# A change to a kernel

A Trainium2 kernel in raw Bass. Each change is traced through the code before it is run; then its result is given, and at the end why.

## The inputs

From the reference program:

~~~python
kernel_name = 'mk_xattn_ffn_d2_seqx_r4_843b65'
~~~

The reference program's inputs, by name, type and shape:

~~~text
x: float32 [2, 512, 256]
ctx_1024: float32 [2, 1024, 256]
fside_Bx16xSxS2_0: float32 [2, 16, 512, 1024]
fside_SxS2_0: float32 [512, 1024]
mask_1x1xSxS2_bk1: bool [1, 1, 512, 1024]
mask_BxS2_bf0: bool [2, 1024]
L0_xattn_Wq: float32 [256, 256]
L0_xattn_bq: float32 [256]
L0_xattn_Wk: float32 [256, 256]
L0_xattn_bk: float32 [256]
L0_xattn_Wv: float32 [256, 256]
L0_xattn_bv: float32 [256]
L0_xattn_Wo: float32 [256, 256]
L0_xattn_bo: float32 [256]
L0_ffn_router_w: float32 [256, 8]
L0_ffn_w0_kernel: float32 [8, 256, 1368]
L0_ffn_w1_kernel: float32 [8, 256, 1368]
L0_ffn_wo_kernel: float32 [8, 1368, 256]
L1_xattn_Wq: float32 [256, 256]
L1_xattn_bq: float32 [256]
L1_xattn_Wk: float32 [256, 256]
L1_xattn_bk: float32 [256]
L1_xattn_Wv: float32 [256, 256]
L1_xattn_bv: float32 [256]
L1_xattn_Wo: float32 [256, 256]
L1_xattn_bo: float32 [256]
L1_ffn_conf_w: float32 [8, 256]
L1_ffn_conf_b: float32 [8]
L1_ffn_gate_w: float32 [8, 1024, 256]
L1_ffn_up_w: float32 [8, 1024, 256]
L1_ffn_down_w: float32 [8, 256, 1024]
L1_ffn_wealth: float32 [8]
~~~

## The kernel

This version passes the check below. Parts that the changes do not touch are left out, as marked.

~~~python
from contextlib import ExitStack, contextmanager
import concourse.bass as bass
from concourse import mybir
F32 = mybir.dt.float32
BF16 = mybir.dt.bfloat16
U8 = mybir.dt.uint8
U32 = mybir.dt.uint32
I32 = mybir.dt.int32
ALU = mybir.AluOpType
ACT = mybir.ActivationFunctionType
AX = mybir.AxisListType
P = 128
B, SQ, SK, D = 2, 512, 1024, 256
NH, DH = 16, 16
TOK = B * SQ
NT = TOK // P
DT = D // P
QT = SQ // P
KT = SK // P
HG = 4
# ... lines 21 to 27 stand in the diff
Q_PARTS = (0, 0, 1, 0, 2, 1)
STACK = 6 * DH
N_DMA = 12
PADROW = STACK
MROW = STACK + 1
ROWS = STACK + 4
AHEAD = 12
NU = NG * B
class Prog:
    def __init__(self, nc, t):
        self.nc, self.t, self.sems = nc, t, []
    def sem(self, name):
        s = self.nc.alloc_semaphore(name=name)
        self.sems.append(s)
        return s
# ... lines 43 to 51 left out
    def sb(self, ctx, name, shape, dt):
        return ctx.enter_context(self.nc.sbuf_tensor(name, shape, dt))
    def banks(self, ctx, name, n):
        return ctx.enter_context(self.nc.psum_tensor(name, [P, n, 512], F32))
class FirstLoads:
    def __init__(self, pr, c):
        self.pr = pr
# ... lines 59 to 64 left out
        self.w_in = [pr.sem(f"wkv_in{l}") for l in range(2)]
        self.ctx_in = [pr.sem(f"ctx_in{i}") for i in range(4)]
        self.id_zero, self.id_done = pr.sem("id_zero"), pr.sem("id_done")
    def tokens(self, sp):
        for i in range(2):
            half = slice(i * NT // 2, (i + 1) * NT // 2)
            sp.dma_start(self.pr.x[:, half], self.pr.t["x"].rearrange("(t p) d -> p t d", p=P)[:, half]
                         ).then_inc(self.x_in[i], 16)
    def context(self, sp):
        t = self.pr.t
        for l in range(2):
            sp.dma_start(self.wk[:, l], t[f"wkT{l}"].rearrange("(t p) n -> p t n", p=P)).then_inc(self.w_in[l], 16)
            sp.dma_start(self.bk[:, l], t[f"bk{l}"]).then_inc(self.w_in[l], 16)
# ... lines 78 to 82 left out
            sp.dma_start(self.wv[:, l], t[f"wvT{l}"].rearrange("(t p) n -> p t n", p=P)).then_inc(self.w_in[l], 16)
            sp.dma_start(self.bv[:, l], t[f"bv{l}"].partition_broadcast(P)).then_inc(self.w_in[l], 16)
    def identities(self, pool):
        pr, nc = self.pr, self.pr.nc
        nc.gpsimd.memset(pr.ident[:], 0.0).then_inc(self.id_zero, 1)
# ... lines 88 to 90 left out
        nc.gpsimd.affine_select(out=pr.ident[:], in_=pr.ident[:], compare_op=ALU.not_equal, fill=1.0,
                                base=0, pattern=[[-1, P]], channel_multiplier=1).then_inc(self.id_done, 1)
        nc.gpsimd.affine_select(out=pr.lower[:], in_=pr.lower[:], compare_op=ALU.is_gt, fill=0.0,
                                base=0, pattern=[[1, P]], channel_multiplier=-1).then_inc(self.id_done, 1)
        pool.wait_ge(self.id_done, 2)
        nc.gpsimd.tensor_copy(pr.ident_bf[:], pr.ident[:]).then_inc(self.id_done, 1)
        for p in range(3):
            blk = slice(32 * p, 32 * p + 32)
            pool.wait_ge(self.id_done, 3 + p)
            nc.gpsimd.tensor_copy(pr.ident3[blk], pr.ident[blk, blk]).then_inc(self.id_done, 1)
        pool.wait_ge(self.id_done, 6)
def passed(eng, step):
    eng.sem_inc(step, 1)
class RowPass:
    def __init__(self, pr, c, l, m, tag):
        self.pr, self.l, self.m = pr, l, m
        self.junk = pr.sb(c, f"junk{tag}", [P, 2, 512], F32)
        self.ps = pr.banks(c, f"s_ps{tag}", 2)
        self.ready, self.done = pr.sem(f"s_ready{tag}"), pr.sem(f"mx_done{tag}")
        self.step = pr.sem(f"row_step{tag}")
    def scores(self, pe, jobs):
        for u, j in jobs:
            i, b = divmod(u, B)
            h, half, qt = j // 8, j % 8 // 4, j % 4
            pe.wait_ge(self.done, u * 32 + j + 1)
            pe.matmul(self.ps[:, j % 2], stack(self.pr.Q[b], MROW, i % 2, h, slice(qt * P, (qt + 1) * P)),
                      stack(self.pr.K[b], MROW, i % 2, h, slice(half * 512, (half + 1) * 512)),
                      start=True, stop=True).then_inc(self.ready, 1)
    def maxima(self, dve, jobs):
        mx = self.m.mx
        for u, j in jobs:
            b = u % B
            h, half, qt = j // 8, j % 8 // 4, j % 4
            dve.wait_ge(self.ready, u * 32 + j + 1)
            first = -4 * BIG
            if half:
                dve.wait_ge(self.done, u * 32 + j + 1 - 4 + 2)
# ... lines 128 to 133 left out
def row_plan(before):
    after = [(u, j) for u in range(1, NU) for j in range(32)]
    plan = {(-1, 0): after[:before]}
    at = before
    for u in range(NU):
        for kt in range(KT):
# ... lines 140 to 143 left out
            at = max(at, n)
# ... lines 145 to 147 left out
def context_products(pr, m, f):
    nc, t = pr.nc, pr.t
    with pr.stage() as c:
        ctxT, wk, wv, bk, bv, w_in, ctx_in = f.ctxT, f.wk, f.wv, f.bk, f.bv, f.w_in, f.ctx_in
        full = pr.sb(c, "k_full", [P, 2, 512], F32)
        rest = pr.sb(c, "k_rest", [P, 2, 512], F32)
        parts = pr.sb(c, "k_parts", [P, 3, DT, B * SK], BF16)
# ... lines 155 to 300 left out
    def __init__(self, pr, c, tag, first=False):
        self.pr, self.tag, self.first = pr, tag, first
# ... lines 303 to 308 left out
        self.s_y, self.s_tr, self.s_yT = (pr.sem(f"{tag}_{x}") for x in ("y", "tr", "yT"))
    def vector(self, dve):
        nc, pr = self.pr.nc, self.pr
# ... lines 312 to 357 left out
def k_stack(pr, sp, l, i, b):
# ... lines 359 to 362 left out
def q_stack(pr, sp, l, i, b):
# ... lines 364 to 370 left out
        for X, rows, value in ((pr.K, slice(STACK, ROWS), 1.0), (pr.Q, slice(STACK, ROWS), 1.0),
                               (pr.K, slice(PADROW, PADROW + 1), 0.0)):
# ... lines 373 to 380 left out
def prepare_attention(pr, l, m, first=None):
    nc, t = pr.nc, pr.t
    with pr.stage() as c:
        norm = NormSteps(pr, c, f"an{l}", first=(l == 0))
# ... lines 385 to 387 left out
        full = pr.sb(c, f"q_full{l}", [P, 2, 512], F32)
        rest = pr.sb(c, f"q_rest{l}", [P, 2, 512], F32)
        parts = m.q_parts
# ... lines 391 to 398 left out
        w_in, m_in = pr.sem(f"wq_in{l}"), pr.sem(f"m_in{l}")
# ... lines 400 to 509 left out
        K, Q, V, load = pr.K, pr.Q, pr.V, pr.load[l]
# ... lines 511 to 522 left out
        pool_step, sp_step = (pr.sem(f"{x}_step{l}") for x in ("pool", "sp"))
# ... lines 524 to 758 left out
def project(pr, c, l, m):
# ... lines 760 to 766 left out
    y_ps = pr.banks(c, f"y_ps{l}", 2)
    o_ready, sum_done, rec_done, o_done = (pr.sem(f"{x}{l}") for x in ("o_ready", "sum_done", "rec_done", "o_done"))
    t_ready, t_done, y_ready, x_done = (pr.sem(f"{x}{l}") for x in ("t_ready", "t_done", "y_ready", "x_done"))
    with nc.Block() as block:
        @block.tensor
        def _(pe):
# ... lines 773 to 779 left out
            def back(i):
# ... lines 781 to 812 left out
        def _(dve):
            def add(i):
# ... lines 815 to 821 left out
            for i in range(NT):
                heads = o_ps[:, i % 3].rearrange("p (h r) -> p h r", h=NH)
# ... lines 824 to 855 left out
def attention_layer(pr, l):
    with pr.stage() as c:
        m = attention_memory(pr, c, l)
        if l == 0:
            with pr.stage() as c0:
                first = FirstLoads(pr, c0)
                m.q_parts = pr.sb(c0, "q_parts0", [P, 3, DT, TOK], BF16)
                prepare_attention(pr, 0, m, first)
                context_products(pr, m, first)
        else:
            m.q_parts = pr.sb(c, "q_parts1", [P, 3, DT, TOK], BF16)
            prepare_attention(pr, 1, m)
        m.out = pr.sb(c, f"o_all{l}", [P, NG, B, SQ], F32)
        attend(pr, l, m)
        project(pr, c, l, m)
def moe_capacity(pr):
    nc, t = pr.nc, pr.t
    HJ = [(j * P, min(P, H0 - j * P)) for j in range((H0 + P - 1) // P)]
    NJ = len(HJ)
    with pr.stage() as c:
# ... lines 876 to 880 left out
        w_in = [pr.sem(f"w_in{s}") for s in range(2)]
        def load_weights(sp, e, s):
            sp.dma_start(w0[s][:], t["w0"][e].rearrange("(t p) h -> p t h", p=P)).then_inc(w_in[s], 16)
            sp.dma_start(w1[s][:], t["w1"][e].rearrange("(t p) h -> p t h", p=P)).then_inc(w_in[s], 16)
            full = (NJ - 1) * P
            sp.dma_start(w2[s][:, 0:NJ - 1], t["w2"][e, 0:full].rearrange("(j p) m -> p j m", p=P)).then_inc(w_in[s], 16)
            sp.dma_start(w2[s][0:H0 - full, NJ - 1], t["w2"][e, full:H0]).then_inc(w_in[s], 16)
        with pr.stage() as c1:
            norm = NormSteps(pr, c1, "fn0")
# ... lines 890 to 895 left out
            spot = [pr.sb(c1, f"spot{k}", [P, NT, CAP], F32) for k in range(2)]
# ... lines 897 to 904 left out
            prod_done, comb_done, disp_done, ct_ready, ct_done, d_ready, d_done = (
                pr.sem(x) for x in ("amount_done", "comb_done", "disp_done", "ct_ready", "ct_done", "d_ready", "d_done"))
            with nc.Block() as block:
# ... lines 908 to 963 left out
                def _(dve):
                    v = nc.vector
                    count = [0]
                    def link(ins):
                        count[0] += 1
                        ins.then_inc(g_step, 1)
                        dve.wait_ge(g_step, count[0])
# ... lines 971 to 1008 left out
                    for g in range(NT + 2):
# ... lines 1010 to 1014 left out
                        if 1 <= g <= NT:
                            dve.wait_ge(prod_done, 2 * g)
                            v.tensor_tensor(comb[:, g - 1], comb[:, g - 1], disp[:, g - 1], ALU.add).then_inc(comb_done, 1)
# ... lines 1018 to 1031 left out
        y_ps = pr.banks(c, "moe_y_ps", 2)
        h_ready, gelu_done, hid_done, e_ready = (pr.sem(x) for x in ("h_ready", "gelu_done", "hid_done", "e_ready"))
        e_copied, ec_in, y_ready, y_done = (pr.sem(x) for x in ("e_copied", "ec_in", "my_ready", "my_done"))
        e_out = [pr.sem("e_out_first"), pr.sem("e_out_last")]
        with nc.Block() as block:
# ... lines 1037 to 1060 left out
            def _(pe):
                with pe.Fori(0, E0 // 2) as i:
                    for s in range(2):
                        e = i * 2 + s
                        pe.wait_ge(w_in[s], i * 64 + 64)
# ... lines 1066 to 1083 left out
                for g in range(NT):
# ... lines 1085 to 1089 left out
                    mm.then_inc(y_ready, 1)
# ... lines 1091 to 1102 left out
            def _(dve):
                nc.vector.memset(eout[:, :, :, 0:1], 0.0).then_inc(e_copied, 2)
                with dve.Fori(0, E0 // 2) as i:
                    for s in range(2):
                        e = i * 2 + s
                        for j, (h0, hn) in enumerate(HJ):
                            dve.wait_ge(gelu_done, e * NJ + j + 1)
                            nc.vector.tensor_tensor(hid[0:hn, j], act_out[0:hn, j % 4], h_ps[0:hn, j % 4, 256:512],
                                                    ALU.mult).then_inc(hid_done, 1)
                        dve.wait_ge(e_ready, e + 1)
                        nc.vector.tensor_copy(eout[:, bass.ds(e, 1)].rearrange("p o r m -> p (o r m)"),
                                              e_ps[:, s]).then_inc(e_copied, 1)
                for g in range(NT):
                    dve.wait_ge(y_ready, g + 1)
                    nc.vector.tensor_tensor(pr.x[:, g], pr.x[:, g], y_ps[:, g % 2, 0:D], ALU.add).then_inc(y_done, 1)
                    dve.wait_ge(y_done, g + 1)
                    nc.vector.bn_stats(pr.stats[:, g], pr.x[:, g])
# ... lines 1120 to 1133 stand in the diff
            sp.dma_start(wd[:, s], t["downT"][e].rearrange("(t p) d -> p t d", p=P)).then_inc(w_in[s], 16)
        with pr.stage() as c1:
            norm = NormSteps(pr, c1, "fn1")
            cw = pr.sb(c1, "conf_w", [P, DT, E1], F32)
            cb = pr.sb(c1, "conf_b", [P, E1], F32)
            wealth = pr.sb(c1, "wealth", [P, E1], F32)
            g3 = lambda name: pr.sb(c1, name, [P, NT, E1], F32)
            g2 = lambda name: pr.sb(c1, name, [P, NT], F32)
            g1 = lambda name: pr.sb(c1, name, [P, E1], F32)
            bids, tmp, chosen, rank, rest = g3("bids"), g3("bid_tmp"), g3("chosen"), g3("rank"), g3("bid_rest")
            both = lambda name: pr.sb(c1, name, [P, 2, NT, E1], F32)
# ... lines 1145 to 1163 stand in the diff
            c_in, y_out, iota_done, l_ready, z_done, sig_done = (
                pr.sem(x) for x in ("c_in", "y_out", "iota_done", "bl_ready", "z_done", "sig_done"))
            b_step, run_done, c_done, r_ready, diff_done, exp_done, hot_done, i_ready = (
                pr.sem(x) for x in ("b_step", "run_done", "c_done", "r_ready", "diff_done", "bexp_done", "hot_done", "i_ready"))
            with nc.Block() as block:
                @block.sync
                def _(sp):
# ... lines 1171 to 1186 stand in the diff
                    norm.pool(pool)
                @block.tensor
                def _(pe):
                    def logits(j):
                        pe.wait_ge(c_in, 48)
                        pe.wait_ge(norm.s_yT, j + 1)
                        for g in (2 * j, 2 * j + 1):
                            for k in range(DT):
                                mm = pe.matmul(rps[:, 0, g * E1:(g + 1) * E1], pr.yT[:, k, g * P:(g + 1) * P], cw[:, k],
                                               start=(k == 0), stop=(k == DT - 1))
                        mm.then_inc(l_ready, 1)
                    norm.tensor(pe, tps, logits)
                    pe.wait_ge(c_done, 1)
                    flat = chosen[:].rearrange("p g e -> p (g e)")
                    pe.matmul(rps[:, 1, 0:NT * E1], pr.lower[:], flat, start=True, stop=True)
# ... lines 1202 to 1215 stand in the diff
                    nc.scalar.activation(low[:], low[:], ACT.Exp).then_inc(exp_done, 1)
                @block.vector
                def _(dve):
                    v = nc.vector
                    n_links = [0]
                    def link(ins):
                        n_links[0] += 1
                        ins.then_inc(b_step, 1)
                        dve.wait_ge(b_step, n_links[0])
                    wide = lambda a: a.unsqueeze(2).broadcast_to([P, NT, E1])
                    by_e = lambda a: a.unsqueeze(1).broadcast_to([P, NT, E1])
                    def best(src, value, one_hot):
# ... lines 1228 to 1234 left out
                    v.tensor_tensor(bids[:], rps[:, 0, 0:NT * E1].rearrange("p (g e) -> p g e", g=NT), by_e(cb[:]),
                                    ALU.add).then_inc(z_done, 1)
# ... lines 1237 to 1244 left out
                    v.tensor_tensor(chosen[:], one[:, 0], one[:, 1], ALU.add).then_inc(c_done, 1)
                    v.tensor_tensor(low[:], top[1][:], top[0][:], ALU.subtract).then_inc(diff_done, 1)
# ... lines 1247 to 1249 left out
                    link(v.tensor_tensor(share[1][:], low[:], share[0][:], ALU.mult))
                    dve.wait_ge(r_ready, 1)
                    flat = lambda bank: rps[:, bank, 0:NT * E1].rearrange("p (g e) -> p g e", g=NT)
                    link(v.tensor_copy(total[:], flat(2)))
                    src = total
                    for i, step in enumerate((1, 2, 4)):
                        dst = run[i % 2]
                        v.tensor_copy(dst[:, 0:step], src[:, 0:step]).then_inc(run_done, 1)
                        v.tensor_tensor(dst[:, step:], src[:, step:], src[:, 0:NT - step], ALU.add).then_inc(run_done, 1)
                        dve.wait_ge(run_done, 2 * i + 2)
                        src = dst
# ... lines 1261 to 1480 stand in the diff
        pr.x = pr.sb(ctx, "x_tok", [P, NT, D], F32)
        pr.y = pr.sb(ctx, "y_tok", [P, NT, D], F32)
        pr.stats = pr.sb(ctx, "x_stats", [P, NT, 6], F32)
        pr.yT = pr.sb(ctx, "y_T", [P, DT, TOK], F32)
# ... lines 1485 to 1501 stand in the diff
    a = {k: np.asarray(x) for k, x in v.items()}
    T = lambda x: np.ascontiguousarray(np.swapaxes(x, -1, -2))
    flag = lambda x: np.ascontiguousarray(x).view(np.uint32)
    t = {
        "x": a["x"].reshape(TOK, D),
        "ctxT": T(a["ctx_1024"].reshape(B * SK, D)),
        "mask": flag(a["mask_1x1xSxS2_bk1"].reshape(SQ, SK)),
        "maskT": flag(T(a["mask_1x1xSxS2_bk1"].reshape(SQ, SK))),
# ... lines 1510 to 1524 left out
            t[f"b{n}{l}"] = a[f"L{l}_xattn_b{n}"]
    return {k: np.ascontiguousarray(x) for k, x in t.items()}
SCRATCH = {
    "k_scr": ([2, 3, D, B * SK], BF16),
    "q_scr": ([2, 3, D, TOK], BF16),
# ... lines 1530 to 1536 stand in the diff
    import concourse.bacc as bacc
    from concourse.bass_utils import run_bass_kernel_spmd
    nc = bacc.Bacc("TRN2", target_bir_lowering=False, num_devices=1)
    arrays = laid_out(inputs)
    t = {k: nc.dram_tensor(f"in_{k}", a.shape, mybir.dt.from_np(a.dtype), kind="ExternalInput").ap()
         for k, a in arrays.items()}
    t["out"] = nc.dram_tensor("out", [TOK, D], F32, kind="ExternalOutput").ap()
# ... lines 1544 to 1548 left out
~~~

## The check

Each version is built for the chip and then run in the instruction-level simulator with its race detector on. The run must end, and the outputs must be finite and agree with the reference within bounds. A version can fail by a data race, a semaphore race, a deadlock, NaN or inf, wrong values, a read of memory that it has not written, or a refusal by the build. The simulator fills memory that was never written with NaN and refuses most reads of bytes that still belong to an earlier tile.

## Change 1, to the kernel above

~~~diff
--- before.py
+++ after.py
@@ -21,7 +21,11 @@
 NG = NH // HG
 E0, H0, CAP = 8, 1368, 32
 E1, I1 = 8, 1024
-TILES = 2 * TOK // P + E1 - 1
+PART = 128
+QUADS = P // PART
+STEPS = (2 * TOK // PART + E1 - 1 + QUADS - 1) // QUADS
+PARTS = STEPS * QUADS
+NS = 4
 BIG = float(2.0 ** 100)
 EPS = 1e-5
 K_PARTS = (0, 1, 0, 2, 0, 1)
@@ -1120,14 +1124,14 @@
 def moe_top2(pr):
     nc, t = pr.nc, pr.t
     with pr.stage() as c:
-        wg = pr.sb(c, "wg", [P, 2, DT, I1], F32)
-        wu = pr.sb(c, "wu", [P, 2, DT, I1], F32)
-        wd = pr.sb(c, "wd", [P, 2, I1 // P, D], F32)
-        rows = pr.sb(c, "row_token", [P, TILES], U32)
-        slots = pr.sb(c, "token_row", [P, 2, NT], U32)
+        wg = pr.sb(c, "wg", [P, NS, DT, I1], F32)
+        wu = pr.sb(c, "wu", [P, NS, DT, I1], F32)
+        wd = pr.sb(c, "wd", [P, NS, I1 // P, D], F32)
+        rows = pr.sb(c, "row_token", [P, STEPS], U32)
+        dest = pr.sb(c, "row_dest", [P, STEPS], U32)
         share = [pr.sb(c, f"share{k}", [P, NT], F32) for k in range(2)]
-        table = pr.sb(c, "tile_table", [P, 2 * TILES + E1], I32)
-        w_in = [pr.sem(f"w1_in{s}") for s in range(2)]
+        table = pr.sb(c, "part_table", [P, PARTS + STEPS + E1], I32)
+        w_in = [pr.sem(f"w1_in{s}") for s in range(NS)]
         def load_weights(sp, e, s):
             sp.dma_start(wg[:, s], t["gateT"][e].rearrange("(t p) i -> p t i", p=P)).then_inc(w_in[s], 16)
             sp.dma_start(wu[:, s], t["upT"][e].rearrange("(t p) i -> p t i", p=P)).then_inc(w_in[s], 16)
@@ -1145,19 +1149,25 @@
             one, pick = both("one_hot"), both("pick")
             top, low = [g2("bid0"), g2("bid1")], g2("bid_low")
             k2 = lambda name: pr.sb(c1, name, [P, 2, NT], F32)
-            place, full, tile_no, slot_f, spot = (k2(x) for x in ("place_in", "full_tiles", "tile_no", "slot_f", "spot_in"))
+            full, slot_f, spot = (k2(x) for x in ("full_steps", "slot_f", "spot_in"))
             total, run = g3("tile_total"), [g3("run0"), g3("run1")]
-            tiles, start = g1("tiles"), g1("start")
+            parts, start, last = g1("parts"), g1("start"), g1("last_step")
             ends = [g1("end0"), g1("end1"), g1("end2")]
             high, low_t = g2("token_high"), g2("token_low")
-            steps = pr.sb(c1, "steps", [P, 8], F32)
-            big = pr.sb(c1, "compare", [P, TILES, 8], F32)
+            part_line = pr.sb(c1, "part_line", [P, TOK // PART], F32)
+            quad_line = pr.sb(c1, "quad_line", [P, STEPS], F32)
+            step_line = pr.sb(c1, "step_line", [P, STEPS], F32)
+            fills = pr.sb(c1, "fills", [P, E1, TOK // PART], F32)
+            spans = pr.sb(c1, "spans", [P, E1, STEPS], F32)
+            past = pr.sb(c1, "past", [P, PARTS, 7], F32)
+            over = pr.sb(c1, "over", [P, 2, NT, STEPS - 1], F32)
             line = pr.sb(c1, "line", [P, P], F32)
-            expert = pr.sb(c1, "expert_of", [P, TILES], F32)
-            odd = pr.sb(c1, "odd", [P, TILES], F32)
+            expert = pr.sb(c1, "expert_of", [P, PARTS], F32)
+            wrap = pr.sb(c1, "wrap", [P, PARTS], F32)
+            token_f = pr.sb(c1, "token_f", [P, 2, STEPS], F32)
             hot_row = pr.sb(c1, "hot_row", [P, 2 * NT, P], BF16)
-            hot_tile = pr.sb(c1, "hot_tile", [P, 2 * NT, TILES], F32)
-            hot_token = pr.sb(c1, "hot_token", [P, 2 * NT, 2, TILES], BF16)
+            hot_step = pr.sb(c1, "hot_step", [P, 2 * NT, STEPS], F32)
+            hot_token = pr.sb(c1, "hot_token", [P, 2 * NT, 3, STEPS], BF16)
             tps = pr.banks(c1, "gtr_ps", 2)
             rps = pr.banks(c1, "bid_ps", 3)
             ips = pr.banks(c1, "row_ps", 1)
@@ -1171,16 +1181,19 @@
                     sp.dma_start(cw[:], t["confT"].rearrange("(t p) e -> p t e", p=P)).then_inc(c_in, 16)
                     sp.dma_start(cb[:], t["conf_b"].partition_broadcast(P)).then_inc(c_in, 16)
                     sp.dma_start(wealth[:], t["wealth"].partition_broadcast(P)).then_inc(c_in, 16)
-                    load_weights(sp, 0, 0)
-                    load_weights(sp, 1, 1)
-                    sp.wait_ge(norm.s_y, NT)
-                    sp.dma_start(t["y_scr"].rearrange("(t p) d -> p t d", p=P), pr.y[:]).then_inc(y_out, 16)
+                    for e in range(NS):
+                        load_weights(sp, e, e)
                     sp.wait_ge(y_out, 16)
                 @block.gpsimd
                 def _(pool):
                     g = nc.gpsimd
                     loose = dict(allow_small_or_imprecise_dtypes=True)
-                    g.iota(steps[:], pattern=[[P, 8]], base=0, channel_multiplier=0, **loose).then_inc(iota_done, 1)
+                    g.iota(part_line[:], pattern=[[PART, TOK // PART]], base=0, channel_multiplier=0,
+                           **loose).then_inc(iota_done, 1)
+                    g.iota(quad_line[:], pattern=[[QUADS, STEPS]], base=0, channel_multiplier=0,
+                           **loose).then_inc(iota_done, 1)
+                    g.iota(step_line[:], pattern=[[P, STEPS]], base=0, channel_multiplier=0,
+                           **loose).then_inc(iota_done, 1)
                     g.iota(line[:], pattern=[[1, P]], base=0, channel_multiplier=0, **loose).then_inc(iota_done, 1)
                     g.iota(high[:], pattern=[[1, NT]], base=0, channel_multiplier=0, **loose).then_inc(iota_done, 1)
                     g.iota(low_t[:], pattern=[[0, NT]], base=0, channel_multiplier=1, **loose).then_inc(iota_done, 1)
@@ -1202,14 +1215,16 @@
                     pe.matmul(rps[:, 2, 0:NT * E1], pr.ones[:], flat, start=True, stop=True).then_inc(r_ready, 1)
                     for n in range(2 * NT):
                         if n % NT == 0:
-                            pe.wait_ge(hot_done, 3 * (n // NT + 1))
-                        mm = pe.matmul(ips[:, 0, 0:2 * TILES], hot_row[:, n],
+                            pe.wait_ge(hot_done, 4 * (n // NT + 1))
+                        mm = pe.matmul(ips[:, 0, 0:3 * STEPS], hot_row[:, n],
                                        hot_token[:, n].rearrange("p o t -> p (o t)"),
                                        start=(n == 0), stop=(n == 2 * NT - 1))
                     mm.then_inc(i_ready, 1)
                 @block.scalar
                 def _(act):
                     norm.scalar(act, tps)
+                    act.wait_ge(norm.s_y, NT)
+                    act.dma_start(t["y_scr"].rearrange("(t p) d -> p t d", p=P), pr.y[:]).then_inc(y_out, 16)
                     act.wait_ge(z_done, 1)
                     nc.scalar.activation(bids[:], bids[:], ACT.Sigmoid).then_inc(sig_done, 1)
                     act.wait_ge(diff_done, 1)
@@ -1261,220 +1276,232 @@
                     count = src[:, NT - 1]
                     link(v.tensor_tensor(rank[:], flat(1), src[:], ALU.add))
                     link(v.tensor_tensor(rank[:], rank[:], total[:], ALU.subtract))
-                    dve.wait_ge(iota_done, 4)
-                    grid = big[:, 0:E1]
-                    link(v.tensor_tensor(grid, count.unsqueeze(2).broadcast_to([P, E1, 8]),
-                                         steps[:].unsqueeze(1).broadcast_to([P, E1, 8]), ALU.is_gt))
-                    link(v.tensor_reduce(tiles[:], grid, AX.X, ALU.add))
-                    link(v.tensor_scalar(tiles[:], tiles[:], 1.0, None, ALU.max))
-                    src = tiles
+                    dve.wait_ge(iota_done, 6)
+                    link(v.tensor_tensor(fills[:], count.unsqueeze(2).broadcast_to([P, E1, TOK // PART]),
+                                         part_line[:].unsqueeze(1).broadcast_to([P, E1, TOK // PART]), ALU.is_gt))
+                    link(v.tensor_reduce(parts[:], fills[:], AX.X, ALU.add))
+                    link(v.tensor_scalar(parts[:], parts[:], 1.0, None, ALU.max))
+                    src = parts
                     for i, step in enumerate((1, 2, 4)):
                         end = ends[i]
                         v.tensor_copy(end[:, 0:step], src[:, 0:step]).then_inc(run_done, 1)
                         v.tensor_tensor(end[:, step:], src[:, step:], src[:, 0:E1 - step], ALU.add).then_inc(run_done, 1)
                         dve.wait_ge(run_done, 2 * i + 8)
                         src = end
-                    link(v.tensor_tensor(start[:], end[:], tiles[:], ALU.subtract))
-                    link(v.tensor_tensor(big[:, :, 0:7], end[:, 0:7].unsqueeze(1).broadcast_to([P, TILES, 7]),
-                                         line[:, 0:TILES].unsqueeze(2).broadcast_to([P, TILES, 7]), ALU.is_le))
-                    link(v.tensor_reduce(expert[:], big[:, :, 0:7], AX.X, ALU.add))
-                    link(v.tensor_tensor(big[:, :, 0:4], expert[:].unsqueeze(2).broadcast_to([P, TILES, 4]),
-                                         line[:, 1:8:2].unsqueeze(1).broadcast_to([P, TILES, 4]), ALU.is_equal))
-                    link(v.tensor_reduce(odd[:], big[:, :, 0:4], AX.X, ALU.add))
-                    link(v.tensor_copy(table[:, 0:TILES], odd[:]))
-                    link(v.tensor_scalar(table[:, TILES:2 * TILES], expert[:], 1.0, None, ALU.add))
-                    link(v.tensor_scalar(table[:, 2 * TILES:], end[:], 1.0, None, ALU.add))
-                    twice = lambda a: a.unsqueeze(1).broadcast_to([P, 2, NT, E1])
-                    link(v.tensor_tensor(pick[:], one[:], twice(rank[:]), ALU.mult))
-                    link(v.tensor_reduce(place[:], pick[:], AX.X, ALU.add))
-                    link(v.tensor_tensor(pick[:, :, :, 0:7], place[:].unsqueeze(3).broadcast_to([P, 2, NT, 7]),
-                                         steps[:, 1:8].unsqueeze(1).unsqueeze(1).broadcast_to([P, 2, NT, 7]), ALU.is_ge))
-                    link(v.tensor_reduce(full[:], pick[:, :, :, 0:7], AX.X, ALU.add))
-                    link(v.tensor_tensor(pick[:], one[:], start[:].unsqueeze(1).unsqueeze(1).broadcast_to([P, 2, NT, E1]),
-                                         ALU.mult))
-                    link(v.tensor_reduce(tile_no[:], pick[:], AX.X, ALU.add))
-                    link(v.scalar_tensor_tensor(out=slot_f[:], in0=tile_no[:], scalar=float(P), in1=place[:],
+                    link(v.tensor_tensor(start[:], end[:], parts[:], ALU.subtract))
+                    link(v.scalar_tensor_tensor(out=rank[:], in0=by_e(start[:]), scalar=float(PART), in1=rank[:],
                                                 op0=ALU.mult, op1=ALU.add))
-                    v.tensor_scalar(slots[:], slot_f[:], float(P), None, ALU.add)
-                    link(v.tensor_tensor(tile_no[:], tile_no[:], full[:], ALU.add))
-                    link(v.scalar_tensor_tensor(out=spot[:], in0=full[:], scalar=-float(P), in1=place[:],
+                    link(v.tensor_tensor(pick[:], one[:], rank[:].unsqueeze(1).broadcast_to([P, 2, NT, E1]), ALU.mult))
+                    link(v.tensor_reduce(slot_f[:], pick[:], AX.X, ALU.add))
+                    link(v.tensor_tensor(over[:], slot_f[:].unsqueeze(3).broadcast_to([P, 2, NT, STEPS - 1]),
+                                         step_line[:, 1:].unsqueeze(1).unsqueeze(1)
+                                         .broadcast_to([P, 2, NT, STEPS - 1]), ALU.is_ge))
+                    link(v.tensor_reduce(full[:], over[:], AX.X, ALU.add))
+                    link(v.scalar_tensor_tensor(out=spot[:], in0=full[:], scalar=-float(P), in1=slot_f[:],
                                                 op0=ALU.mult, op1=ALU.add))
                     for k in range(2):
                         mine = slice(k * NT, (k + 1) * NT)
-                        link(v.tensor_tensor(hot_tile[:, mine], tile_no[:, k].unsqueeze(2).broadcast_to([P, NT, TILES]),
-                                             line[:, 0:TILES].unsqueeze(1).broadcast_to([P, NT, TILES]), ALU.is_equal))
+                        link(v.tensor_tensor(hot_step[:, mine], full[:, k].unsqueeze(2).broadcast_to([P, NT, STEPS]),
+                                             line[:, 0:STEPS].unsqueeze(1).broadcast_to([P, NT, STEPS]), ALU.is_equal))
                         for o, x in enumerate((high, low_t)):
-                            v.tensor_tensor(hot_token[:, mine, o], hot_tile[:, mine],
-                                            x[:].unsqueeze(2).broadcast_to([P, NT, TILES]), ALU.mult).then_inc(hot_done, 1)
+                            v.tensor_tensor(hot_token[:, mine, o], hot_step[:, mine],
+                                            x[:].unsqueeze(2).broadcast_to([P, NT, STEPS]), ALU.mult).then_inc(hot_done, 1)
+                        v.tensor_scalar(hot_token[:, mine, 2], hot_step[:, mine], float(k + 1), None,
+                                        ALU.mult).then_inc(hot_done, 1)
                         v.tensor_tensor(hot_row[:, mine], spot[:, k].unsqueeze(2).broadcast_to([P, NT, P]),
                                         line[:].unsqueeze(1).broadcast_to([P, NT, P]), ALU.is_equal).then_inc(hot_done, 1)
+                    link(v.tensor_tensor(past[:], end[:, 0:7].unsqueeze(1).broadcast_to([P, PARTS, 7]),
+                                         line[:, 0:PARTS].unsqueeze(2).broadcast_to([P, PARTS, 7]), ALU.is_le))
+                    link(v.tensor_reduce(expert[:], past[:], AX.X, ALU.add))
+                    link(v.tensor_scalar(wrap[:], expert[:], float(NS), -float(NS), ALU.is_ge, ALU.mult))
+                    link(v.tensor_tensor(table[:, 0:PARTS], wrap[:], expert[:], ALU.add))
+                    link(v.tensor_scalar(table[:, PARTS:PARTS + STEPS], expert[:, QUADS - 1::QUADS], 1.0, None, ALU.add))
+                    link(v.tensor_tensor(spans[:], end[:].unsqueeze(2).broadcast_to([P, E1, STEPS]),
+                                         quad_line[:].unsqueeze(1).broadcast_to([P, E1, STEPS]), ALU.is_gt))
+                    link(v.tensor_reduce(last[:], spans[:], AX.X, ALU.add))
+                    link(v.tensor_copy(table[:, PARTS + STEPS:], last[:]))
                     dve.wait_ge(i_ready, 1)
-                    link(v.tensor_copy(odd[:], ips[:, 0, TILES:2 * TILES]))
-                    link(v.scalar_tensor_tensor(out=rows[:], in0=ips[:, 0, 0:TILES], scalar=float(P), in1=odd[:],
-                                                op0=ALU.mult, op1=ALU.add))
-        now = pr.sb(c, "rows_now", [P, 2], U32)
+                    link(v.tensor_copy(token_f[:, 0], ips[:, 0, STEPS:2 * STEPS]))
+                    link(v.scalar_tensor_tensor(out=token_f[:, 1], in0=ips[:, 0, 0:STEPS], scalar=float(P),
+                                                in1=token_f[:, 0], op0=ALU.mult, op1=ALU.add))
+                    link(v.tensor_copy(rows[:], token_f[:, 1]))
+                    link(v.scalar_tensor_tensor(out=dest[:], in0=ips[:, 0, 2 * STEPS:3 * STEPS], scalar=float(TOK),
+                                                in1=token_f[:, 1], op0=ALU.mult, op1=ALU.add))
         xg = pr.sb(c, "xg", [P, 2, D], F32)
-        xgT = pr.sb(c, "xg_T", [P, DT, P], F32)
+        xgT = pr.sb(c, "xg_T", [P, 2, DT, P], F32)
         silu = pr.sb(c, "silu", [P, 2, 512], F32)
         prod = pr.sb(c, "silu_up", [P, 2, 512], F32)
         prodT = pr.sb(c, "silu_up_T", [P, 8, P], F32)
-        y_all = pr.sb(c, "y_all", [P, TILES + 1, D], F32)
-        back = pr.sb(c, "y_back", [P, NT, 2, D], F32)
+        y_row = pr.sb(c, "y_rows", [P, 2, D], F32)
+        back = pr.sb(c, "y_back", [P, 2, NT, D], F32)
         gu_ps = pr.banks(c, "gu_ps", 4)
         tr_ps = pr.banks(c, "pt_ps", 2)
         xt_ps = pr.banks(c, "xt_ps", 1)
         y_ps = pr.banks(c, "y2_ps", 1)
         xg_in = [pr.sem(f"xg_in{s}") for s in range(2)]
-        ready, pool_step, now_done, xt_ready, xT_done = (
-            pr.sem(x) for x in ("weights_ready", "pool_step", "now_done", "xt_ready", "xT_done"))
-        g_ready, u_ready, silu_done, prod_done, tr_ready = (
-            pr.sem(x) for x in ("g_ready", "u_ready", "silu_done", "prod_done", "tr_ready"))
-        pT_done = [pr.sem("pT_done0"), pr.sem("pT_done1")]
-        y_ready, y_copied, y_sent, x_done = (pr.sem(x) for x in ("y2_ready", "y2_copied", "y2_sent", "x2_done"))
-        x_out, back_in = pr.sem("x_out"), [pr.sem(f"back_in{g}") for g in range(NT)]
-        def tiles_of(eng, tile):
-            with eng.Fori(0, TILES // 2) as i:
-                for s in range(2):
-                    tile(i * 2 + s, i, s, True)
-            tile(TILES - 1, TILES // 2, 0, False)
+        y_sent = [pr.sem(f"y_sent{s}") for s in range(2)]
+        ready, xt_ready, xT_done = (pr.sem(x) for x in ("weights_ready", "xt_ready", "xT_done"))
+        g_ready, u_ready, silu_done, prod_done = (pr.sem(x) for x in ("g_ready", "u_ready", "silu_done", "prod_done"))
+        tr_ready, pT_done = [pr.sem(f"tr_ready{h}") for h in range(2)], [pr.sem(f"pT_done{h}") for h in range(2)]
+        y_ready, y_copied, x_done, x_out = (pr.sem(x) for x in ("y2_ready", "y2_copied", "x2_done", "x_out"))
+        back_in = [pr.sem(f"back_in{n}") for n in range(4)]
+        HT = NT // 2
+        def all_sent(eng):
+            eng.wait_ge(y_sent[0], 16 * (STEPS - STEPS // 2))
+            eng.wait_ge(y_sent[1], 16 * (STEPS // 2))
+        def results_back(eng, k, half):
+            eng.dma_start(back[:, k, half * HT:(half + 1) * HT],
+                          t["contrib"][(k + 1) * TOK + half * HT * P:(k + 1) * TOK + (half + 1) * HT * P]
+                          .rearrange("(t p) d -> p t d", p=P)).then_inc(back_in[2 * k + half], 16)
         with nc.Block() as block:
             @block.sync
             def _(sp):
-                def arrived(n, s):
-                    sp.wait_ge(w_in[s], n * 48 + 48)
+                def arrived(e):
+                    sp.wait_ge(w_in[e % NS], e // NS * 48 + 48)
                     sp.sem_inc(ready, 1)
-                arrived(0, 0)
-                arrived(0, 1)
-                with sp.Fori(1, E1 // 2) as i:
-                    for s in range(2):
-                        last = sp.value_load(table[0:1, bass.ds(i * 2 + s - 2 + 2 * TILES, 1)], min_val=1, max_val=TILES + 1)
-                        sp.wait_ge(y_ready, last)
-                        load_weights(sp, i * 2 + s, s)
-                        arrived(i, s)
+                for e in range(NS):
+                    arrived(e)
+                for e in range(NS, E1):
+                    at = PARTS + STEPS + e - NS
+                    last_step = sp.value_load(table[0:1, at:at + 1], min_val=1, max_val=STEPS)
+                    sp.wait_ge(y_ready, last_step)
+                    load_weights(sp, e, e % NS)
+                    if e > NS:
+                        arrived(e - 1)
+                arrived(E1 - 1)
+                all_sent(sp)
+                for half in range(2):
+                    results_back(sp, 0, half)
                 for g in range(NT):
-                    sp.wait_ge(x_done, 2 * g + 2)
+                    sp.wait_ge(x_done, NT + g + 1)
                     sp.dma_start(t["out"][g * P:(g + 1) * P], pr.x[:, g]).then_inc(x_out, 16)
                 sp.wait_ge(x_out, 16 * NT)
             @block.gpsimd
             def _(pool):
-                def fetch(T, s):
-                    pool.wait_ge(xt_ready, T + 1)
-                    pool.sem_inc(pool_step, 1)
-                    nc.gpsimd.tensor_copy(now[:, s:s + 1], rows[:, bass.ds(T, 1)]).then_inc(now_done, 1)
-                    pool.wait_ge(now_done, T + 1)
-                    pool.sem_inc(pool_step, 1)
-                    pool.indirect_dma_start(out=xg[:, s], out_offset=None, in_=t["y_scr"],
-                                            in_offset=bass.IndirectOffsetOnAxis(ap=now[:, s:s + 1], axis=0),
-                                            bounds_check=TOK - 1).then_inc(xg_in[s], 16)
-                tiles_of(pool, lambda T, i, s, has_next: fetch(T, s))
-                pool.wait_ge(y_sent, 16 * (TILES + 1))
-                for g in range(NT):
-                    for k in range(2):
-                        pool.indirect_dma_start(out=back[:, g, k], out_offset=None, in_=t["row_scr"],
-                                                in_offset=bass.IndirectOffsetOnAxis(ap=slots[:, k, g:g + 1], axis=0),
-                                                bounds_check=(TILES + 1) * P - 1).then_inc(back_in[g], 16)
+                def fetch(T):
+                    if T >= 2:
+                        pool.wait_ge(xt_ready, T - 1)
+                    pool.indirect_dma_start(out=xg[:, T % 2], out_offset=None, in_=t["y_scr"],
+                                            in_offset=bass.IndirectOffsetOnAxis(ap=rows[:, T:T + 1], axis=0),
+                                            bounds_check=TOK - 1).then_inc(xg_in[T % 2], 16)
+                def deliver(T):
+                    pool.wait_ge(y_copied, T + 1)
+                    if T:
+                        pool.wait_ge(y_sent[1 - T % 2], (T - 1) // 2 * 16 + 16)
+                    pool.indirect_dma_start(out=t["contrib"],
+                                            out_offset=bass.IndirectOffsetOnAxis(ap=dest[:, T:T + 1], axis=0),
+                                            in_=y_row[:, T % 2], in_offset=None,
+                                            bounds_check=3 * TOK - 1).then_inc(y_sent[T % 2], 16)
+                fetch(0)
+                fetch(1)
+                for T in range(STEPS):
+                    if T + 2 < STEPS:
+                        fetch(T + 2)
+                    deliver(T)
             @block.tensor
             def _(pe):
-                pe.sem_inc(xt_ready, 2)
-                pe.sem_inc(y_ready, 1)
-                def turn_x(T, i, s):
-                    pe.wait_ge(xg_in[s], i * 16 + 16)
+                slot_reg = [[pe.alloc_register(f"weight_slot{s}{q}") for q in range(QUADS)] for s in range(2)]
+                def turn_x(T):
+                    pe.wait_ge(xg_in[T % 2], T // 2 * 16 + 16)
                     for k in range(DT):
-                        mm = pe.transpose(xt_ps[:, 0, k * P:(k + 1) * P], xg[:, s, k * P:(k + 1) * P], pr.ident[:])
+                        mm = pe.transpose(xt_ps[:, 0, k * P:(k + 1) * P], xg[:, T % 2, k * P:(k + 1) * P], pr.ident[:])
                     mm.then_inc(xt_ready, 1)
-                def up(w, slot, bank, h, done):
+                def slots_of(T):
+                    return [pe.snap(r, min_val=0, max_val=NS - 1) for r in slot_reg[T % 2]]
+                def up(T, w, slots, bank, h, done):
                     for k in range(DT):
-                        mm = pe.matmul(gu_ps[:, bank], xgT[:, k], w[:, bass.ds(slot, 1), k, h * 512:(h + 1) * 512],
-                                       start=(k == 0), stop=(k == DT - 1))
+                        for q in range(QUADS):
+                            rq = slice(q * PART, (q + 1) * PART)
+                            mm = pe.matmul(gu_ps[rq, bank], xgT[:, T % 2, k, rq],
+                                           w[:, bass.ds(slots[q], 1), k, h * 512:(h + 1) * 512],
+                                           start=(k == 0), stop=(k == DT - 1))
                     mm.then_inc(done, 1)
                 def turn_prod(T, h):
-                    pe.wait_ge(prod_done, T * 2 + h + 3)
+                    pe.wait_ge(prod_done, 2 * T + h + 1)
                     for j in range(4):
                         mm = pe.transpose(tr_ps[:, h, j * P:(j + 1) * P], prod[:, h, j * P:(j + 1) * P], pr.ident[:])
-                    mm.then_inc(tr_ready, 1)
-                def down(T, slot, h):
+                    mm.then_inc(tr_ready[h], 1)
+                def down(T, slots, h):
                     pe.wait_ge(pT_done[h], T + 1)
-                    if h == 0:
-                        pe.wait_ge(y_copied, T + 1)
+                    if h == 0 and T:
+                        pe.wait_ge(y_copied, T)
                     for j in range(4 * h, 4 * h + 4):
-                        mm = pe.matmul(y_ps[:, 0, 0:D], prodT[:, j], wd[:, bass.ds(slot, 1), j],
-                                       start=(j == 0), stop=(j == 7))
+                        for q in range(QUADS):
+                            rq = slice(q * PART, (q + 1) * PART)
+                            mm = pe.matmul(y_ps[rq, 0, 0:D], prodT[:, j, rq], wd[:, bass.ds(slots[q], 1), j],
+                                           start=(j == 0), stop=(j == 7))
                     if h == 1:
                         mm.then_inc(y_ready, 1)
-                slot_reg = [pe.alloc_register(f"weight_slot{s}") for s in range(2)]
-                def start(T, s):
-                    pe.reg_load(slot_reg[s], table[0:1, bass.ds(T, 1)])
-                    need = pe.value_load(table[0:1, bass.ds(T + TILES, 1)], min_val=1, max_val=E1)
+                def begin(T):
+                    for q in range(QUADS):
+                        pe.reg_load(slot_reg[T % 2][q], table[0:1, T * QUADS + q:T * QUADS + q + 1])
+                    need = pe.value_load(table[0:1, PARTS + T:PARTS + T + 1], min_val=1, max_val=E1)
                     pe.wait_ge(ready, need)
                     pe.wait_ge(xT_done, T + 1)
-                    pe.wait_ge(prod_done, T * 2 + 1)
-                    up(wg, slot_of(s), 0, 0, g_ready)
-                def slot_of(s):
-                    return pe.snap(slot_reg[s], min_val=0, max_val=1)
-                def tile(T, i, s, has_next):
-                    slot = slot_of(s)
-                    up(wu, slot, 1, 0, u_ready)
-                    pe.wait_ge(prod_done, T * 2 + 2)
-                    up(wg, slot, 2, 1, g_ready)
+                    if T:
+                        pe.wait_ge(prod_done, 2 * T - 1)
+                    slots = slots_of(T)
+                    up(T, wg, slots, 0, 0, g_ready)
+                    return slots
+                turn_x(0)
+                slots = begin(0)
+                for T in range(STEPS):
+                    up(T, wu, slots, 1, 0, u_ready)
+                    if T:
+                        pe.wait_ge(prod_done, 2 * T)
+                    up(T, wg, slots, 2, 1, g_ready)
                     turn_prod(T, 0)
-                    up(wu, slot, 3, 1, u_ready)
-                    if has_next:
-                        turn_x(T + 1, i + s, 1 - s)
-                    down(T, slot, 0)
+                    if T + 1 < STEPS:
+                        turn_x(T + 1)
+                    up(T, wu, slots, 3, 1, u_ready)
+                    down(T, slots, 0)
                     turn_prod(T, 1)
-                    if has_next:
-                        start(T + 1, 1 - s)
-                    down(T, slot, 1)
-                turn_x(0, 0, 0)
-                start(0, 0)
-                tiles_of(pe, tile)
+                    after = begin(T + 1) if T + 1 < STEPS else None
+                    down(T, slots, 1)
+                    slots = after
             @block.scalar
             def _(act):
-                def send(n):
-                    act.wait_ge(y_copied, n + 1)
-                    act.dma_start(t["row_scr"][bass.ds(n * P, P)], y_all[:, bass.ds(n, 1)]
-                                  .rearrange("p o d -> p (o d)")).then_inc(y_sent, 16)
-                def tile(T, i, s, has_next):
+                for T in range(STEPS):
                     for h in range(2):
                         act.wait_ge(g_ready, T * 2 + h + 1)
                         nc.scalar.activation(silu[:, h], gu_ps[:, 2 * h], ACT.Silu).then_inc(silu_done, 1)
-                        if h == 0:
-                            send(T)
-                tiles_of(act, tile)
-                send(TILES)
+                all_sent(act)
+                for half in range(2):
+                    results_back(act, 1, half)
             @block.vector
             def _(dve):
                 def turn_x_out(T):
-                    dve.wait_ge(xt_ready, T + 3)
-                    nc.vector.tensor_copy(xgT[:], xt_ps[:, 0, 0:D].rearrange("p (k n) -> p k n", k=DT)).then_inc(xT_done, 1)
+                    dve.wait_ge(xt_ready, T + 1)
+                    nc.vector.tensor_copy(xgT[:, T % 2], xt_ps[:, 0, 0:D].rearrange("p (k n) -> p k n", k=DT)
+                                          ).then_inc(xT_done, 1)
                 def multiply(T, h):
                     dve.wait_ge(silu_done, T * 2 + h + 1)
                     dve.wait_ge(u_ready, T * 2 + h + 1)
                     nc.vector.tensor_tensor(prod[:, h], silu[:, h], gu_ps[:, 2 * h + 1], ALU.mult).then_inc(prod_done, 1)
-                def tile(T, i, s, has_next):
+                def turn_prod_out(T, h):
+                    dve.wait_ge(tr_ready[h], T + 1)
+                    nc.vector.tensor_copy(prodT[:, 4 * h:4 * h + 4],
+                                          tr_ps[:, h].rearrange("p (j n) -> p j n", j=4)).then_inc(pT_done[h], 1)
+                turn_x_out(0)
+                for T in range(STEPS):
                     multiply(T, 0)
                     turn_prod_out(T, 0)
+                    if T + 1 < STEPS:
+                        turn_x_out(T + 1)
                     multiply(T, 1)
-                    if has_next:
-                        turn_x_out(T + 1)
                     turn_prod_out(T, 1)
-                    dve.wait_ge(y_ready, T + 2)
-                    nc.vector.tensor_copy(y_all[:, bass.ds(T + 1, 1)].rearrange("p o d -> p (o d)"),
-                                          y_ps[:, 0, 0:D]).then_inc(y_copied, 1)
-                def turn_prod_out(T, h):
-                    dve.wait_ge(tr_ready, T * 2 + h + 1)
-                    nc.vector.tensor_copy(prodT[:, 4 * h:4 * h + 4],
-                                          tr_ps[:, h].rearrange("p (j n) -> p j n", j=4)).then_inc(pT_done[h], 1)
-                nc.vector.memset(y_all[:, 0], 0.0).then_inc(y_copied, 1)
-                nc.vector.memset(prod[:, :, 0:1], 0.0).then_inc(prod_done, 2)
-                turn_x_out(0)
-                tiles_of(dve, tile)
-                for g in range(NT):
-                    dve.wait_ge(back_in[g], 32)
-                    for k in range(2):
-                        nc.vector.scalar_tensor_tensor(out=pr.x[:, g], in0=back[:, g, k], scalar=share[k][:, g:g + 1],
+                    dve.wait_ge(y_ready, T + 1)
+                    if T >= 2:
+                        dve.wait_ge(y_sent[T % 2], T // 2 * 16)
+                    nc.vector.tensor_copy(y_row[:, T % 2], y_ps[:, 0, 0:D]).then_inc(y_copied, 1)
+                for k in range(2):
+                    for g in range(NT):
+                        if g % HT == 0:
+                            dve.wait_ge(back_in[2 * k + g // HT], 16)
+                        if k:
+                            dve.wait_ge(x_done, g + 1)
+                        nc.vector.scalar_tensor_tensor(out=pr.x[:, g], in0=back[:, k, g], scalar=share[k][:, g:g + 1],
                                                        in1=pr.x[:, g], op0=ALU.mult, op1=ALU.add).then_inc(x_done, 1)
-                        dve.wait_ge(x_done, 2 * g + k + 1)
 def main_program(nc, t):
     with ExitStack() as ctx:
         pr = Prog(nc, t)
@@ -1485,17 +1512,18 @@
         pr.ident = pr.sb(ctx, "ident", [P, P], F32)
         pr.ident_bf = pr.sb(ctx, "ident_bf", [P, P], BF16)
         pr.ident3 = pr.sb(ctx, "ident3", [3 * 32, 32], BF16)
-        pr.K = [pr.sb(ctx, f"k_stack{b}", [P, 2, HG, SK], BF16) for b in range(B)]
-        pr.Q = [pr.sb(ctx, f"q_stack{b}", [P, 2, HG, SQ], BF16) for b in range(B)]
         pr.load = [[pr.sem(f"kq_in{l}{b}") for b in range(B)] for l in range(2)]
-        pr.V = [pr.sb(ctx, f"v_unit{b}", [P, KT, HG, 32], F32) for b in range(B)]
         pr.lower = pr.sb(ctx, "lower", [P, P], F32)
         pr.ones = pr.sb(ctx, "ones", [P, P], F32)
         pr.desc = pr.sb(ctx, "desc", [P, 8], F32)
         pr.place = pr.sb(ctx, "place", [P, CAP], F32)
-        attention_layer(pr, 0)
-        moe_capacity(pr)
-        attention_layer(pr, 1)
+        with ExitStack() as heads:
+            pr.K = [pr.sb(heads, f"k_stack{b}", [P, 2, HG, SK], BF16) for b in range(B)]
+            pr.Q = [pr.sb(heads, f"q_stack{b}", [P, 2, HG, SQ], BF16) for b in range(B)]
+            pr.V = [pr.sb(heads, f"v_unit{b}", [P, KT, HG, 32], F32) for b in range(B)]
+            attention_layer(pr, 0)
+            moe_capacity(pr)
+            attention_layer(pr, 1)
         moe_top2(pr)
 def laid_out(v):
     import numpy as np
@@ -1530,7 +1558,7 @@
     "mask_scr": ([3, P, KT, SQ], BF16),
     "v_scr": ([P, B * KT, D], F32),
     "y_scr": ([TOK, D], F32),
-    "row_scr": ([(TILES + 1) * P, D], F32),
+    "contrib": ([3 * TOK, D], F32),
     "e_scr": ([E0, NT * CAP, D], F32),
 }
 def kernel(**inputs):
~~~

### Trace

1. Hunks in order.
- Constants: `TILES` becomes `PART=128`, `QUADS=1`, `STEPS=(16+7)//1=23`, `PARTS=23`; `NS=4` weight slots.
- `moe_top2` buffers: `wg`, `wu`, `wd` get 4 slots; new `dest`; `table` is 23+23+8=54 wide; `w_in` has 4 semaphores.
- First-block scratch: new lines and compare grids; `hot_token` gets a third plane.
- Sync: four weight loads. The `y_scr` store moves to ACT. Pool: six iotas.
- PE: `hot_done` counts 4 per half, 69 columns. DVE: new slot arithmetic.
- Second block: unrolled loops, gather from `rows`, scatter to `contrib`, two-slot `xgT` and `y_row`, split `tr_ready` and `y_sent`.
- `main_program`: K, Q and V live in an inner stack, freed before `moe_top2`. Scratch `contrib` is [3072, 256].

2. Space. The three weights take 32 KiB each, 96 KiB, against 48 before. K, Q and V free 32+16+8=56 KiB. The 23.5 KiB `y_all` becomes 2 KiB. The total falls, far from the limit. Are freed K/Q/V bytes still being read when the first weight DMAs land? Their users sit inside `attention_layer` and `moe_capacity` blocks that end before `moe_top2` starts. The text of `stage` is left out; nothing printed contradicts that block boundary. PSUM in block two is 4+2+1+1=8 banks, as before.

3. First block, iotas. Pool increments `iota_done` six times and DVE has `dve.wait_ge(iota_done, 6)`, so all six are required. The values stay below 2944, exact in fp32.

4. `y_scr` store: `act.wait_ge(norm.s_y, NT)` then `act.dma_start(...).then_inc(y_out, 16)`; sync ends with `sp.wait_ge(y_out, 16)`. The DMA page allows ACT to issue plain copies. The store is complete before the block ends, ahead of any gather.

5. Slot arithmetic. `parts` is max(1, ceil(count/128)). With counts summing to 2048, the sum of parts is at most (2048+8*127)/128, so 23. `rank` becomes start*128+rank, written over itself element for element. `pick` reduces it to `slot_f`, at most 2943. `over` compares with 128..2816 over 22 columns, giving full=floor(slot/128); `spot` is the remainder. For slot 300: full 2, spot 44, correct. Each dependent step goes through `link` or, in the running sums, a wait on `run_done`. The last dims of `over`, 22, match `step_line[:, 1:]`.

6. `hot_token` planes hold g (0..7), p (0..127) and k+1 (1 or 2), all exact in bf16. Each k increments `hot_done` four times; PE waits 4 then 8. The matmul writes 3*23=69 columns in one bank. Then token=128*g+p and dest=(k+1)*1024+token. Each `scalar_tensor_tensor` has one PSUM input, with `token_f` as the SBUF one, within the PSUM page's one-PSUM-input limit for VectorE. `rows` and `dest` are written on all 128 partitions.

7. Unused slots: the matmul gives 0, so rows=0 and dest=0. Does a scatter with repeated index 0 spoil anything? The Trainium skill's DMA page says repeated indices in one plain scatter leave one writer's data. Row 0 is in the first 1024 rows of `contrib`, and `results_back` reads only from row (k+1)*1024. Harmless to values. Each real destination is unique, and every token has two picks, so rows 1024..3071 are all written.

8. Table. `wrap` is -4 where expert>=4, so wrap+expert is 0..3. Columns 23..45 hold expert+1, 1..8. Columns 46..53 hold `last`=end[e], 1..23. All 54 are written, and all fit the min/max of the loads. Tail steps past end[7] get expert 7, legal.

9. Weights. Four `arrived` calls make ready=4. Then e=4 waits y_ready>=end[0]. PE's steps 0..end[0]-1 have incremented that on their last down matmul, so slot 0 is free. Load 5 follows after end[1], then arrived(4) waits w_in[0]>=96. Could expert 4 wait for ever? It runs after experts 0..3, while arrived(4) needs only expert 1 done; arrived(6) needs expert 3 done, before expert 6. No cycle. Each w_in wait takes the full 48 of its three DMAs.

10. Gather. fetch(0) and fetch(1) are free; fetch(2) waits xt_ready>=1, meaning turn_x(0) has read `xg[0]`. Middle: fetch(12) waits 11, turn_x(10). Last: fetch(22) waits 21. Only one DMA per `xg_in` parity is in flight, since that turn_x awaited the previous one.

11. Scatter. deliver(1) waits y_copied 2 and y_sent[0] 16; deliver(12) waits y_sent[1]>=11//2*16+16=96, and odd steps 1..11 make six, 96. Consecutive scatters never overlap, which also orders their writes to row 0. DVE at T=12 waits y_sent[0]>=96, even steps 0..10, before reusing `y_row[0]`. `all_sent` waits 192 and 176 for 12 even and 11 odd steps, correct.

12. PE and DVE at step T. Bank 0: begin(T+1) waits prod_done 2T+1, so silu(T,0) is done. Bank 1: written after begin(T)'s wait 2T-1, multiply(T-1,0). Banks 2 and 3: wait 2T, multiply(T-1,1). At T=0 no waits are needed. `xt_ps`: turn_x(T+1) follows begin(T)'s xT_done T+1. `xgT[(T+1)%2]` is rewritten after xt_ready T+2, behind up(T-1) in PE order; the TensorE page states matmuls complete in program order. `tr_ps[h]`: down(T-1,h) waited pT_done[h] T first. `prodT`: turn_prod(T,h) follows down(T-1,h). `y_ps`: down(T,0) waits y_copied T. `silu[h]`: ACT's g_ready follows the prod_done of the earlier reader.

13. Deadlock by order. PE at step T: bank 1, bank 2, turn_prod(T,0), turn_x(T+1), bank 3, down(T,0), turn_prod(T,1), begin(T+1), down(T,1). DVE: multiply 0, turn out 0, turn_x_out(T+1), multiply 1, turn out 1, y copy. Each DVE wait is raised by an earlier PE item. Pool issues fetch(T+1) after deliver(T-2) and before deliver(T-1), and the fetch's own wait needs only turn_x(T-1). No cycle at 0, 12 or 22, where `begin` is skipped.

14. Registers: slots alternate between two registers, and down(T,1) uses the old value after begin(T+1) loads the other. `snap` follows each `reg_load`. The unrolled 23 snaps and loads rely on liveness allocation, which bacc does.

15. Tail. `back_in[2k+half]` gets 16 from one DMA each; DVE waits at g=0 and 4. For k=1, `dve.wait_ge(x_done, g + 1)` covers the earlier add to the same x. Output waits 8+g+1. Memsets of `prod` and `y_all` are gone, along with the +1 and +2 offsets in their waits.

16. Weighing: no fault is found. The riskiest new access is the scatter to `contrib` with repeated row 0; `pool.wait_ge(y_sent[1 - T % 2], (T - 1) // 2 * 16 + 16)` orders it across steps, and row 0 is never read. Residual doubt lies in the unseen stage code and register allocation. The forecast is a pass.

Verdict before the run: it passes the check (chance of passing: 83 in 100).

### Result

The version passed the check.

## Why change 1 passed

A near version failed with a data race:

~~~text
RaceCondition: Single-core race (core 0)
WRITE(contrib) without proper synchronization with prior op WRITE(contrib) that updates y_sent0 to 64, but this WRITE only waited on y_sent0 >= 48 since its last clear or decrement (313 increments before that are not counted). Both are SDMA packets (numbered per (queue, engine) ring, over the whole run, in the order their producers registered them): prior is packets on SWDGE queue 0 (qPoolDynamic) engines 8,9,10,11,12,13,14,15 (#15 on engine 0); current is packets on SWDGE queue 0 (qPoolDynamic) engines 0,1,2,3,4,5,6,7,8,9,10,11,12,13,14,15 (#17 on engine 0): the two DMAs spray these bytes ove [cut]
[cut]
~~~

From that version to this one:

~~~diff
--- before.py
+++ after.py
@@ -1387,4 +1387,6 @@
                 def deliver(T):
                     pool.wait_ge(y_copied, T + 1)
+                    if T:
+                        pool.wait_ge(y_sent[1 - T % 2], (T - 1) // 2 * 16 + 16)
                     pool.indirect_dma_start(out=t["contrib"],
                                             out_offset=bass.IndirectOffsetOnAxis(ap=dest[:, T:T + 1], axis=0),
~~~

The easiest place to break is the scatter into `contrib`. The product of `hot_row` and `hot_token` is zero where a slot has no pick, so an unused slot gets `dest` 0, and several steps can write row 0 of `contrib`. The values do no harm, since `results_back` reads only from row `(k + 1) * TOK` on, but the writes still need an order. The DMA page says DMAs are unordered on the same engine or queue and that the full completion count is the order to use.

`pool.wait_ge(y_sent[1 - T % 2], (T - 1) // 2 * 16 + 16)` gives it: deliver(7) waits `y_sent[0]` >= 64, the completion of deliver(6).

The near version lacks those two lines. Its message has a `contrib` write against a prior one that takes `y_sent0` to 64, with only 48 waited for. Even steps 0, 2, 4, 6 raise it to 16, 32, 48, 64, so the prior is deliver(6). The later write is likely deliver(7): it inherits 48 through `y_copied` from DVE's `dve.wait_ge(y_sent[T % 2], T // 2 * 16)` at step 6. That wait guards reuse of `y_row`, not `contrib`. Shared row 0 is the likely overlap; the message prints no row.

The trace in hindsight. The forecast was right. Steps 7 and 11 decided it: they found the repeated row 0 and the wait that makes consecutive scatters take turns, which is the line the near version lacks.

Steps 2 and 13 each hold a false statement. Step 2 says "The 23.5 KiB `y_all`"; the old tile count is 16+7=23, so `y_all` held 24 rows of 256 floats, 24 KiB per partition. The fall in space stands. Step 13 says "Each DVE wait is raised by an earlier PE item", but `silu_done` is raised by ACT and `y_sent` by Pool's scatters; its finding of no cycle stands.

Step 2 rested on the left-out text of `stage`, and step 14 on a guess about register allocation. The pass settles both for the build and the simulator only; the chip was not run.

To carry over. When an indirect scatter sends padding rows to one shared dump row, check that each scatter waits for the full completion count of the one before; a wait that only frees one slot of a two-slot source buffer leaves the newest scatter unordered.
